# A change to a kernel

A Trainium2 kernel in raw Bass. Each change is traced through the code before it is run; then its result is given, and at the end why.

## The inputs

The reference program's inputs, by name, type and shape:

~~~text
L0_attn_x: float32 [8, 1024, 256]
L0_attn_w_down_q: float32 [128, 256]
L0_attn_w_down_kv: float32 [128, 256]
L0_attn_w_up_q: float32 [1024, 128]
L0_attn_w_up_k: float32 [1024, 128]
L0_attn_w_up_v: float32 [1024, 128]
L0_attn_w_out: float32 [256, 1024]
L0_attn_ln_scale: float32 [256]
L0_attn_ln_bias: float32 [256]
L0_ffn_gate_W: float32 [256, 8]
L0_ffn_W1: float32 [8, 256, 128]
L0_ffn_b1: float32 [8, 128]
L0_ffn_W2: float32 [8, 128, 256]
L0_ffn_b2: float32 [8, 256]
L0_ffn_Ws1: float32 [256, 128]
L0_ffn_bs1: float32 [128]
L0_ffn_Ws2: float32 [128, 256]
L0_ffn_bs2: float32 [256]
L0_ffn_route_scale: float32 []
~~~

## The kernel

This version passes the check below. Parts that the changes do not touch are left out, as marked.

~~~python
import concourse.bass as bass
from concourse import mybir
from contextlib import ExitStack
class Once:
    def __init__(self, eng):
        self.eng, self.seen = eng, {}
    def wait_ge(self, sem, value):
        if self.seen.get(sem.name, 0) < value:
            self.eng.wait_ge(sem, value)
            self.seen[sem.name] = value
class Signal:
    def __init__(self, sem, by=1, begun=0):
        self.sem, self.by, self.at, self.n = sem, by, {}, begun
    def expect(self, keys):
        for key in keys:
            self.n += self.by
            self.at[key if isinstance(key, tuple) else (key,)] = self.n
        return self
    def __call__(self, *key):
        return self.sem, self.at[key]
    def past(self, *key):
        return self.sem, self.at.get(key, 0)
class Banks:
    def __init__(self, n, uses):
        self.of = {use: i % n for i, use in enumerate(uses)}
        self.before = {use: uses[i - n] if i >= n else None for i, use in enumerate(uses)}
def macaron_kernel(nc, a, out):
    fp32, fp32r, bf16 = mybir.dt.float32, mybir.dt.float32r, mybir.dt.bfloat16
    ALU, ACT, AX = mybir.AluOpType, mybir.ActivationFunctionType, mybir.AxisListType
    NB, S, D = 8, 1024, 256
    T = S // 128
    E, H = 8, 128
    NE = E + 1
    G = 2 * E + 1
    GK = 32 + G
    GF0 = 64
    NP = 8
    GP = 2
    NPT = 6
    NAT = 4
    NH = 4
    NX = 3
    EPS = 1e-5
    SCALE = 0.125
    BIG = 3.0e38
    LAG = 3
    AHEAD = 3
    def rows(x, b):
        return x[b * S:(b + 1) * S, :].rearrange("(i p) d -> p i d", p=128)
    x1 = nc.dram_tensor("x1", [NB * S, D], fp32, kind="Internal").ap()
    x2 = nc.dram_tensor("x2", [NB * S, D], fp32, kind="Internal").ap()
    ctx = ExitStack()
    X0 = ctx.enter_context(nc.sbuf_tensor("X0", [128, T, D], fp32))
    Y0 = ctx.enter_context(nc.sbuf_tensor("Y0", [128, T, D], fp32))
    XS = ctx.enter_context(nc.sbuf_tensor("XS", [128, T, D], fp32))
    ident = ctx.enter_context(nc.sbuf_tensor("ident", [128, 128], fp32))
    lns = ctx.enter_context(nc.sbuf_tensor("lns", [128, 4], fp32))
    WD = [ctx.enter_context(nc.sbuf_tensor(x, [128, 2 * 128], fp32)) for x in ("WDq", "WDkv")]
    WU = [ctx.enter_context(nc.sbuf_tensor(x, [128, S], fp32)) for x in ("WQ", "WK")]
    gWp = ctx.enter_context(nc.sbuf_tensor("gWp", [128, 2, 128], fp32r))
    b2s = ctx.enter_context(nc.sbuf_tensor("b2s", [GK, D], fp32r))
    sel, desc = (ctx.enter_context(nc.sbuf_tensor(x, [n, E], fp32)) for x, n in (("sel", 2 * E), ("desc", 128)))
    rsc, b1 = (ctx.enter_context(nc.sbuf_tensor(x, [128, n], fp32)) for x, n in (("rsc", 1), ("b1", NE)))
    ahead = Signal(ctx.enter_context(nc.semaphore("ahead")), 16).expect(range(5))
    def once():
        return [("stats", i) for i in range(4)] + [("spread", 0), None, None] + [("norm", i) for i in range(4)]
    counts = {}
    def ffn(tag, src, dst, second, held):
        with ExitStack() as local:
            def sb(name, shape, dt):
                return local.enter_context(nc.sbuf_tensor(tag + name, shape, dt))
            def sig(name, by=1):
                before = counts.get(name)
                counts[name] = now = Signal(before.sem if before else ctx.enter_context(nc.semaphore("f" + name)), by,
                                            before.n if before else 0)
                return now
            W2h, W2l = sb("W2h", [128, NE * D], fp32r), sb("W2l", [128, NE * D], fp32r)
            W1h, W1l = sb("W1h", [128, NE, 2, H], fp32r), sb("W1l", [128, NE, 2, H], fp32r)
            gWf = sb("gWf", [128, 2 * E], fp32)
            LT = sb("LT", [2 * E, S], fp32)
            GB = [sb(f"GB{i}", [128, E, 512], fp32) for i in range(2)]
            W1f, W2f = (g[:, :, :].rearrange("p e n -> p (e n)")[:, 0:NE * 2 * H] for g in GB)
            b2f = sb("b2f", [GK, D], fp32)
            XB = [X0, XS, sb("XB2", [128, T, D], fp32)]
            XH = [sb(f"XH{i}", [128, 2, S], fp32r) for i in range(2)]
            XL = [sb(f"XL{i}", [128, 2, S], fp32r) for i in range(2)]
            ST, MV, RS = sb("ST", [128, T, 6], fp32), sb("MV", [128, T, 2], fp32), sb("RS", [128, T], fp32)
            HALF = sb("HALF", [128, T], fp32)
            EG, SC = sb("EG", [128, T * E], fp32), sb("SC", [128, T, E], fp32)
# ... lines 90 to 92 left out
            DN, WA, WB = sb("DN", [128, T], fp32), sb("WA", [128, T], fp32), sb("WB", [128, T], fp32)
            GF = sb("GF", [128, T, E], fp32)
            G2 = sb("G2", [128, T, GF0 + E], fp32r)
            GT = [sb(f"GT{i}", [GK, S], fp32r) for i in range(2)]
            GR = [sb(f"GR{i}", [GF0 + E, S], fp32) for i in range(2)]
            GD = [nc.dram_tensor(f"{tag}GD{i}", [E, S], fp32, kind="Internal").ap() for i in range(2)]
            HB = [sb(f"HB{i}", [128, 512], fp32) for i in range(NH)]
            GF32 = [sb(f"GF32{i}", [128, 512], fp32) for i in range(NH)]
            GH = [sb(f"GH{i}", [128, 512], fp32r) for i in range(NH)]
            GL = [sb(f"GL{i}", [128, 512], fp32r) for i in range(NH)]
            PO = local.enter_context(nc.psum_tensor(tag + "PO", [128, 1024], fp32))
            PS = [local.enter_context(nc.psum_tensor(f"{tag}PS{i}", [128, 512], fp32)) for i in range(2)]
            PM = [local.enter_context(nc.psum_tensor(f"{tag}PM{i}", [128, 512], fp32)) for i in range(4)]
            units = [(b, t, e) for b in range(NB) for t in range(2) for e in range(NE)]
            N = len(units)
            last_unit = {b: 18 * b + 17 for b in range(NB)}
            def prepare(b):
                normed = [s and (s[0], b, 0, s[1]) for s in once()] if b or not second else []
                picks = [("pick", b, i) for i in range(8)]
                return (normed + [None] + [("turn", b, t, c) for t in range(2) for c in range(2)] + [None]
                        + [("logit", b, t) for t in range(2)] + [None, ("choose", b)] + picks
                        + [None] * 4 + [("gates", b)])
            def after():
                again = [s and (s[0], NB, r, s[1]) for r in range(2) for s in once()]
                return [None] * (2 * LAG + 2) + [("next", 0), None, None] + again if not second else []
            order, first = [], prepare(0)
# ... lines 119 to 121 left out
            for n in range(N + LAG):
                if n < N:
                    b, t, e = units[n]
                    if t == 0 and e == 0:
                        order += ready
                        ready = prepare(b + 1) if b + 1 < NB else after()
# ... lines 128 to 139 left out
            def named(*names):
                return [step for step in order if step[0] in names]
# ... lines 142 to 149 left out
            dve_w = sig("wd").expect(["w1"])
            stats = sig("stats").expect([s[1:3] for s in named("spread")])
            means = sig("means").expect([s[1:3] for s in named("spread")])
            scales = sig("scales", 2).expect([s[1:3] for s in named("spread")])
            normed = sig("normed").expect([s[1:3] for s in named("norm") if s[3] == 3])
            turned, high, low = (sig(x).expect([s[1:] for s in named("turn")]) for x in ("turned", "high", "low"))
            logits, logit_out = sig("logits").expect(halves), sig("logito").expect(halves)
            lined, sigm, picked = sig("lined").expect(batches), sig("sigm").expect(batches), sig("picked", 26).expect(batches)
            gate_t, gate_out = sig("gatet").expect(halves), sig("gateo", 2).expect(halves)
            landed = [sig(f"gd{t}", 16).expect(batches) for t in range(2)]
            spread = [[sig(f"gb{t}{e}", 16).expect(batches) for e in range(E)] for t in range(2)]
            upped, acted = sig("up").expect(range(N)), sig("acted").expect(range(N))
            gated = sig("gated").expect([n for n in range(N) if units[n][2] < E])
# ... lines 163 to 166 left out
            def gate_ready(n):
                return gated(n) if units[n][2] < E else acted(n)
# ... lines 169 to 172 left out
            def freed(use):
                if use[0] == "turn":
                    return low(*use[1:])
                if use[0] == "up":
                    return acted(use[1])
                if use[0] == "logit":
                    return logit_out(*use[1:])
                if use[0] == "choose":
                    return sigm(use[1])
                return gate_out(use[1], use[2])
            def tensor(pe):
                def take(ring, use):
                    if ring.before[use]:
                        pe.wait_ge(*freed(ring.before[use]))
                    return ring.of[use]
                for step in order:
# ... lines 189 to 239 left out
                    elif name == "down":
# ... lines 241 to 245 left out
                        for i in range(4):
                            o, tok = PO[:, i * D:(i + 1) * D], slice(i * 128, (i + 1) * 128)
                            if n and e == 0 and i % 2 == 0:
                                before = units[n - 1]
                                pe.wait_ge(*added(before[0], before[1], i // 2))
                            pe.eng.matmul(o, GH[n % NH][:, tok], W2h[:, cols], start=e == 0 and i % 2 == 0, stop=False,
                                          skip_group_check=True)
                            pe.eng.matmul(o, GH[n % NH][:, tok], W2l[:, cols], start=False, stop=False, skip_group_check=True)
# ... lines 254 to 319 left out
            def vector(dve):
                def then(ins):
                    ins.then_inc(picked.sem)
                    then.done += 1
                    dve.wait_ge(picked.sem, then.done)
                then.done = picked(0)[1] - 26
                def wide_of(x):
                    return x[:, :].unsqueeze(2).broadcast_to([128, T, E])
                descending = desc[:, :].unsqueeze(1).broadcast_to([128, T, E])
                for step in order:
# ... lines 330 to 335 left out
                    elif name in ("stats", "spread", "norm"):
                        _, b, r, i = step
                        X = Y0 if r else X0 if b == NB else XB[b % NX]
                        if name == "stats":
                            if b == NB:
                                dve.wait_ge(*(normed(NB, 0) if r else fetched(0)))
# ... lines 342 to 345 left out
                            if i == 3:
                                ins.then_inc(stats.sem)
                        elif name == "spread":
                            dve.wait_ge(*stats(b, r))
                            for k in range(T):
                                ins = dve.eng.bn_aggr(MV[:, k, :], ST[:, k, :])
# ... lines 352 to 414 left out
                    elif name == "gate":
                        n = step[1]
                        b, t, e = units[n]
                        if e < E:
                            dve.wait_ge(*acted(n))
                            dve.wait_ge(*spread[t][e](b))
                            dve.wait_ge(*low_h.past(n - NH))
                            dve.eng.tensor_tensor(GF32[n % NH][:, :], HB[n % NH][:, :], GB[t][:, e, :],
# ... lines 423 to 433 left out
            def gpsimd(pool):
# ... lines 435 to 447 left out
                for step in order:
                    name = step[0]
                    if name == "spread":
                        _, b, r, _ = step
                        pool.wait_ge(*means(b, r))
                        pool.eng.tensor_scalar(RS[:, :], MV[:, :, 1], EPS, None, ALU.add).then_inc(scales.sem)
                        pool.wait_ge(scales.sem, scales(b, r)[1] - 1)
                        pool.eng.tensor_tensor(RS[:, :], RS[:, :], HALF[:, :], ALU.pow).then_inc(scales.sem)
                    elif name == "w2":
                        pool.wait_ge(*act_w("w2"))
                        pool.wait_ge(*seconds("w2"))
                        if not second:
                            pool.eng.tensor_tensor(b2s[32:GK, :], b2f[32:GK, :], b2s[32:GK, :], ALU.subtract).then_inc(pool_w.sem)
                            pool.wait_ge(*pool_w("b2"))
                        pool.eng.tensor_tensor(W2l[:, :], W2f, W2h[:, :], ALU.subtract).then_inc(pool_w.sem)
                        pool.wait_ge(*pool_w("w2"))
                    elif name == "split":
                        n = step[1]
                        pool.wait_ge(*high_h(n))
                        pool.wait_ge(*downed.past(n - NH))
                        pool.eng.tensor_tensor(GL[n % NH][:, :], GF32[n % NH][:, :], GH[n % NH][:, :],
                                               ALU.subtract).then_inc(low_h.sem)
            def sync(sp):
                def load(b):
                    sp.wait_ge(*stored[b % NX].past(b - NX))
                    sp.eng.dma_start(XB[b % NX][:, :, :], rows(src, b)).then_inc(loaded[b % NX].sem, 16)
                if not second:
                    load(0)
                    for x, name in ((ident, "ident"), (gWf, "gate"), (sel, "sel"), (rsc, "rs"), (desc, "desc"), (b1, "b1")):
                        sp.eng.dma_start(x[:, :], a[name]).then_inc(small.sem, 16)
                sp.eng.dma_start(W1f, a["W1"]).then_inc(firsts.sem, 16)
                if not second:
                    sp.eng.dma_start(b2f[:, :], a["b2"]).then_inc(seconds.sem, 16)
                sp.eng.dma_start(W2f, a["W2"]).then_inc(seconds.sem, 16)
                for sem, count in held:
                    sp.wait_ge(sem, count)
                for b in range(1, NX):
                    load(b)
                for step in order:
                    name = step[0]
                    if name == "gates":
                        _, b = step
                        for t in range(2):
                            sl = slice(t * 512, (t + 1) * 512)
                            if b == 0:
                                sp.wait_ge(*(pool_w("w2") if t else dve_w("w1")))
                            sp.wait_ge(gate_out.sem, gate_out(b, t)[1] - 1)
                            for e in range(E):
                                sp.wait_ge(*spread[t][e].past(b - 2))
                            sp.eng.dma_start(GD[b % 2][:, sl], GR[b % 2][GF0:GF0 + E, sl]).then_inc(landed[t].sem, 16)
                        for t in range(2):
                            sl = slice(t * 512, (t + 1) * 512)
                            sp.wait_ge(*landed[t](b))
                            for e in range(E):
                                if b:
                                    sp.wait_ge(*gated(18 * (b - 1) + 9 * t + e))
                                line = GD[b % 2][e:e + 1, sl].broadcast_to([128, 512])
                                sp.eng.dma_start(GB[t][:, e, :], line).then_inc(spread[t][e].sem, 16)
                    elif name == "down":
                        b, t, e = units[step[1]]
                        if t == 1 and e == NE - 1:
                            sp.wait_ge(*added(b, 1, 1))
                            sp.eng.dma_start(rows(dst, b), XB[b % NX][:, :, :]).then_inc(stored[b % NX].sem, 16)
                            if b + NX < NB:
                                load(b + NX)
                    elif name == "next":
                        for x, source in ((lns, "ln"), (WD[0], "wdq"), (WD[1], "wdkv"), (WU[0], "wq"), (WU[1], "wk")):
                            sp.eng.dma_start(x[:, :], a[source]).then_inc(ahead.sem, 16)
                        sp.wait_ge(*stored[0](0))
                        sp.wait_ge(*stored[(NB - 2) % NX](NB - 2))
                        sp.eng.dma_start(X0[:, :, :], rows(dst, 0)).then_inc(fetched.sem, 16)
                for b in range(NB - NX, NB - 1 if not second else NB):
                    sp.wait_ge(*stored[b % NX](b))
            launch(tensor, scalar, vector, gpsimd, sync)
            return [stored[(NB - 1) % NX](NB - 1)]
    def launch(tensor, scalar, vector, gpsimd, sync):
        with nc.Block() as block:
            @block.tensor
            def _(eng):
                tensor(Once(eng))
            @block.scalar
            def _(eng):
                scalar(Once(eng))
            @block.vector
            def _(eng):
                vector(Once(eng))
            @block.gpsimd
            def _(eng):
                gpsimd(Once(eng))
            @block.sync
            def _(eng):
                sync(Once(eng))
    def attention(src, dst, held):
        with ExitStack() as local:
            def sb(name, shape, dt):
                return local.enter_context(nc.sbuf_tensor("at" + name, shape, dt))
            def sig(name, by=1):
                return Signal(ctx.enter_context(nc.semaphore("at" + name)), by)
            WV, WO = sb("WV", [128, S], fp32), sb("WO", [128, NP * D], fp32)
            COS, SIN = sb("COS", [128, S], fp32), sb("SIN", [128, S], fp32)
            ones = sb("ones", [128, 64], fp32)
            XB, Y = [X0, XS], Y0
            ST, MV, RS = sb("ST", [128, T, 6], fp32), sb("MV", [128, T, 2], fp32), sb("RS", [128, T], fp32)
            HALF, NG = sb("HALF", [128, T], fp32), sb("NG", [128, T], fp32)
            A, B = sb("A", [128, 2 * T], fp32), sb("B", [128, 2 * T], fp32)
            C = [[sb(f"CQ{i}", [128, S], fp32), sb(f"CKV{i}", [128, S], fp32)] for i in range(2)]
            HT = sb("HT", [128, 2, 512], fp32)
            U = sb("U", [128, 2, S], fp32)
            R = [sb(f"R{i}", [128, 512], fp32) for i in range(2)]
            VT = [sb(f"VT{i}", [128, 512], fp32) for i in range(2)]
            QH, QL, KH, KL = ([sb(f"{x}{i}", [128, S], fp32r) for i in range(2)] for x in ("QH", "QL", "KH", "KL"))
            SH = [sb(f"SH{t}", [128, 2, 512], fp32) for t in range(2)]
            V = [sb(f"V{i}", [128, T, 128], fp32) for i in range(2)]
            PT = [sb(f"PT{i}", [128, 2, 512], fp32) for i in range(NPT)]
            R, VT = R + [PT[1][:, h, :] for h in range(2)], VT + [PT[2][:, h, :] for h in range(2)]
            ACC = [sb(f"ACC{i}", [128, 2, 512], fp32) for i in range(3)]
            RSUM, RQ = [sb(f"RSUM{i}", [128, S], fp32) for i in range(2)], sb("RQ", [128, 2, 16], fp32)
            RI = sb("RI", [128, 16], fp32)
            RD = [nc.dram_tensor(f"atRD{i}", [2, S], fp32, kind="Internal").ap() for i in range(2)]
            AT = sb("AT", [128, NAT, S], fp32)
            NM = sb("NM", [128, 2, 2, 4, 2], fp32)
            MC, ML = sb("MC", [128, 2, 2, 4], fp32), [sb(f"ML{t}", [8, 128], fp32) for t in range(2)]
            MD = [nc.dram_tensor(f"atMD{i}", [2, 2 * 512], fp32, kind="Internal").ap() for i in range(2)]
            PO = local.enter_context(nc.psum_tensor("atPO", [128, 512], fp32))
            PS = [local.enter_context(nc.psum_tensor(f"atPS{i}", [128, 2, 512], fp32)) for i in range(3)]
            OT = local.enter_context(nc.psum_tensor("atOT", [128, 512], fp32))
            HI = [slice(0, 64), slice(64, 128)]
            NN = NB * NP
            PER = 8
            begin, early, late, end = ((0, 0), {}), ((0, 1), {}), ((1, 0), {}), ((1, 1), {})
            def at(table, m, period, *steps):
                (tick, _), steps_of = table
                steps_of.setdefault(2 * (PER * (m - 1) + period) + tick, []).extend(steps)
            TURNS = [(-21, late), (-20, late), (-17, early), (-17, late), (-9, early), (-9, late), (-8, early), (-8, late)]
            for m in range(NN):
                b, p = divmod(m, NP)
                if p == 0:
                    names = ("turn", "latent")
                    uses = [(name, b, t, i) for t in range(2) for name in names for i in range(2)]
                    if b == 0:
                        uses = [(name, b, t, i) for name in names for t in range(2) for i in range(2)]
                    for (period, table), use in zip(TURNS, uses):
                        at(table if b else early, m, period if b else -7, use)
                    if b:
                        for i in range(4):
                            at(end, m, -40 + i, ("stats", b, i))
                        for k in range(T):
                            at(end, m, -33 + k, ("norm", b, k))
                        at(end, m, -36, ("spread", b))
                for k, (i, t) in enumerate(((0, 0), (1, 0), (1, 1), (0, 1))):
                    at(early, m, k - 6, ("raise", m, i, t))
                    at(end, m, k - 5, ("rotate", m, i, t))
                at(end, m, -1, ("high", m, 1))
                at(early, m, 0, ("high", m, 0))
                at(end, m, 0, ("klow", m))
                at(early, m, 1, ("value", m, 0))
                at(end, m, 1, ("qlow", m))
                at(early, m, 6, ("value", m, 1))
                for t in range(2):
                    at(begin, m, 5 + 4 * t, ("minus", m, t))
                    at(late, m, 5 + 4 * t, ("row", m, t))
                    at(early, m, 6 + 4 * t, ("shift", m, t))
                    at(late, m, 14 + 4 * t, ("sum", m, t))
                if m < NN - 1:
                    at(end, m, 19, ("invert", m))
                    at(end, m, 20, ("inverse", m))
                    at(end, m, 21, ("broadcast", m))
                    at(begin, m, 23, ("divide", m, 0), ("divide", m, 1))
                if p % GP == GP - 1:
                    for u, (period, table) in enumerate([(24, early), (24, late), (27, late), (28, late)]):
                        at(table, m, period, ("outward", m, u))
                if p == NP - 1:
                    for u, period in enumerate((25, 26, 28, 30)):
                        at(end, m, period, ("store", b, u))
                        if b + 2 < NB:
                            at(end, m, period + 3 - u // 2, ("load", b + 2, u))
            at(end, NN - 4, 0, ("next", 0))
            for i in range(4):
                at(end, NN - 4, 3 + i, ("stats", NB, i))
            for k in range(T):
                at(end, NN - 4, 10 + k, ("norm", NB, k))
            at(end, NN - 4, 7, ("spread", NB))
            def tile(name, x):
                n, r = divmod(x, 2 * T)
                return [(name, n, r // T, r % T)] if 0 <= n < NN else []
            def most_of(x):
                n, r = divmod(x + 14, 2 * T)
                return [("most", n, r // 2, r % 2)] if 0 <= n < NN else []
            def others_of(x):
                return [step for (tick, _), table in (begin, early, late, end) if tick == x % 2 for step in table.pop(x, [])]
            order = []
            for x in range(-42, 2 * PER * (NN + 4), 3):
                order += tile("score", x) + most_of(x) + tile("fill", x + 2) + tile("score", x + 1)
                order += others_of(x) + tile("attend", x - 1)
                order += [step for step in tile("gather", x - 1) if step[3] % 4 and step[1:3] + (step[3] // 4,) != (NN - 1, 1, 1)]
                order += most_of(x + 1) + tile("score", x + 2) + most_of(x + 2)
                if x % T == T - 1:
                    order += tile("fill", x + 3) + tile("attend", x) + others_of(x + 1) + tile("fill", x + 4) + tile("attend", x + 1)
                else:
                    order += tile("fill", x + 3) + others_of(x + 1) + tile("fill", x + 4) + tile("attend", x) + tile("attend", x + 1)
                order += [step for i in range(2) for step in tile("gather", x + i)
                          if step[3] % 4 and step[1:3] + (step[3] // 4,) != (NN - 1, 1, 1)] + others_of(x + 2)
            assert not any(table for _, table in (begin, early, late, end))
            def events(*names):
                return [step[1:] for step in order if step[0] in names]
            def filler(n, t, j):
                x = (2 * n + t) * T + j
                return 2 if x % 3 == 2 else x % 2
            SEQ = {(0, 0): 0, (1, 0): 1, (1, 1): 2, (0, 1): 3}
            def swap_of(n, i, t):
                at_ = SEQ[i, t]
                before = [x for x, y in SEQ.items() if y == (at_ - 2) % 4][0]
                if n == 0:
                    return at_, None
                if n == 1 and at_ < 2:
                    return at_, (0, *[x for x, y in SEQ.items() if y == at_][0])
                return at_ % 2, (n, *before) if at_ >= 2 else (n - 1, *before)
            heads, halves = [(n,) for n in range(NN)], [(n, t) for n in range(NN) for t in range(2)]
            ups, outs = sig("w1", 16).expect(range(2)), sig("w2", 16).expect(range(2))
            loaded = [sig(f"ld{u}", 16).expect(range(1, NB)) for u in range(4)]
            stored = [sig(f"st{u}", 16).expect(range(NB)) for u in range(4)]
            made = sig("made").expect(range(2))
            stats, means = (sig(x).expect(events("spread")) for x in ("stats", "means"))
            scales = sig("scales").expect([(b, k) for b, in events("spread") for k in range(11 if b < NB else 4)])
            normed = sig("normed").expect(events("spread"))
            fetched = sig("fetched", 16).expect(range(1))
            turned, hidden = (sig(x).expect(events("turn")) for x in ("turned", "hidden"))
            latent, latent_out = (sig(x).expect(events("latent")) for x in ("latent", "latento"))
            raised, raw, cosine = (sig(x).expect(events("raise")) for x in ("raised", "raw", "cosine"))
            swapped = [sig(f"swap{k}", 32).expect([s for s in events("raise") if swap_of(*s)[0] == k]) for k in range(4)]
            rotated = sig("rotated").expect(events("rotate"))
            high = sig("high").expect(events("high"))
            qlow, klow = (sig(x).expect(events(x)) for x in ("qlow", "klow"))
            valued, value_out = (sig(x).expect(events("value")) for x in ("valued", "valueo"))
            most, most_out = (sig(x).expect(events("most")) for x in ("most", "mosto"))
            minus = sig("minus").expect(halves)
            row, row_out = sig("row").expect(halves), sig("rowo").expect(halves)
            written = sig("written", 16).expect(halves)
            shift = [sig(f"shift{t}", 16).expect(heads) for t in range(2)]
            filled = [sig(f"filled{i}").expect([s for s in events("fill") if filler(*s) == i]) for i in range(3)]
            score, grown = (sig(x).expect(events("score")) for x in ("score", "grown"))
            attended, attend_out = sig("attended").expect(events("attend")), sig("attendo").expect(halves)
            gathered = sig("gathered").expect(events("gather"))
            summed, sum_out = sig("sum").expect(halves), sig("sumo").expect(halves)
            columns, inverse, lines = sig("columns", 64).expect(heads), sig("inverse", 2).expect(heads), sig("lines", 32).expect(heads)
            broadcast = sig("broadcast", 32).expect(heads)
            ended = sig("ended").expect([(t, x) for t in range(2) for x in ("inverse", "divided")])
            divided = sig("divided").expect(halves)
            outward, added = (sig(x).expect(events("outward")) for x in ("outward", "added"))
            def group(n):
                return n - n % GP + GP - 1
            def acc(n, t, half):
                return (2 * (2 * n + t) + half) % 3
            def summed_before(n, t, half):
                use = 2 * (2 * n + t) + half - 3
                return summed.past(use // 4, use // 2 % 2)
            def earlier(n, t, j, by):
                k = (2 * n + t) * T + j - by
                return (k // T // 2, k // T % 2, k % T) if k >= 0 else None
            others = [s for s in order if s[0] in ("turn", "latent", "raise", "value", "row", "sum", "outward")]
            first = others[:12]
            assert [s[0] for s in first] == ["turn"] * 4 + ["latent"] * 4 + ["raise"] * 4
            room = {use: PS[i // 2 % 3][:, i % 2, :] for i, use in enumerate(first)}
            other_before = dict(zip(first[6:], first))
            other_before.update(zip(others[13:-4], others[12:]))
            room.update({use: PS[i // 2][:, i % 2, :] for i, use in enumerate(others[-4:])})
            assert others[-4:] == [("outward", NN - 1, u) for u in range(4)]
            def place(use):
                return room.get(use, OT[:, :])
            def buffer(b, t):
                return PT[0] if (b, t) == (0, 1) else HT
            FREED = {"turn": hidden, "latent": latent_out, "raise": cosine, "value": value_out,
                     "row": row_out, "outward": added,
                     "sum": lambda n, t: sum_out(n, t) if n < NN - 1 else ended(t, "inverse")}
            ring = Banks(3, [s for s in order if s[0] in ("score", "most")])
            def tensor(pe):
                def free(use):
                    before = other_before.get(use)
                    if before:
                        pe.wait_ge(*FREED[before[0]](*before[1:]))
                def take(use):
                    before = ring.before[use]
                    if before:
                        pe.wait_ge(*(grown if before[0] == "score" else most_out)(*before[1:]))
                    else:
                        for i in (2 * ring.of[use] + 6, 2 * ring.of[use] + 7):
                            pe.wait_ge(*FREED[first[i][0]](*first[i][1:]))
                    return PS[ring.of[use]]
                for step in order:
                    name = step[0]
                    if name == "turn":
                        _, b, t, c = step
                        free(step)
                        if b:
                            pe.wait_ge(*normed(b))
                        pe.wait_ge(*ahead(4))
                        o = place(step)
                        for i in range(4):
                            ins = pe.eng.transpose(o[:, i * 128:(i + 1) * 128],
                                                   Y[:, 4 * t + i, c * 128:(c + 1) * 128], ident[:, :])
                        ins.then_inc(turned.sem)
                    elif name == "latent":
                        _, b, t, i = step
                        free(step)
                        pe.wait_ge(*hidden(b, t, 1))
                        for c in range(2):
                            ins = pe.eng.matmul(place(step), WD[i][:, c * 128:(c + 1) * 128], buffer(b, t)[:, c, :],
                                                start=c == 0, stop=c == 1)
                        ins.then_inc(latent.sem)
                    elif name == "raise":
                        _, n, i, t = step
                        b, p = divmod(n, NP)
                        free(step)
                        pe.wait_ge(*latent_out(b, 1, 1))
                        pe.wait_ge(*ahead(4))
                        for c in range(2):
                            ins = pe.eng.matmul(place(step)[HI[c], :], WU[i][:, p * 128 + 64 * c:p * 128 + 64 * c + 64],
                                                C[b % 2][i][:, t * 512:(t + 1) * 512], start=True, stop=True)
                        ins.then_inc(raised.sem)
                    elif name == "value":
                        _, n, t = step
                        b, p = divmod(n, NP)
                        free(step)
                        pe.wait_ge(*latent_out(b, 1, 1))
                        pe.wait_ge(*outs(1))
                        for i in range(4):
                            for c in range(2):
                                tok = (4 * t + i) * 128 + 64 * c
                                ins = pe.eng.matmul(OT[HI[c], i * 128:(i + 1) * 128], C[b % 2][1][:, tok:tok + 64],
                                                    WV[:, p * 128:(p + 1) * 128], start=True, stop=True)
                        ins.then_inc(valued.sem)
                    elif name == "most":
                        _, n, q, t = step
                        bank = take(step)
                        pe.wait_ge(*high(n, 1))
                        pe.wait_ge(*high(n, 0))
                        for h in range(2):
                            ins = pe.eng.matmul(bank[:, h, :], QH[n % 2][HI[h], q * 128:(q + 1) * 128],
                                                KH[n % 2][HI[h], t * 512:(t + 1) * 512], start=True, stop=True)
                        ins.then_inc(most.sem)
                    elif name == "row":
                        _, n, t = step
# ... lines 790 to 793 left out
                    elif name == "score":
# ... lines 795 to 802 left out
                        pairs = ((KL[n % 2], QH[n % 2]), (KH[n % 2], QL[n % 2]), (KH[n % 2], QH[n % 2]))
                        for k, (kk, q) in enumerate(pairs):
                            for h in range(2):
                                ins = pe.eng.matmul(bank[:, h, :], kk[HI[h], keys], q[HI[h], sl], start=False, stop=k == 2,
                                                    skip_group_check=True)
                        ins.then_inc(score.sem)
                    elif name == "attend":
                        _, n, t, j = step
                        pe.wait_ge(*value_out(n, j // 4))
                        if j == 0 and (n or t):
                            pe.wait_ge(*(attend_out(n, 0) if t else attend_out(n - 1, 1)))
                        pe.wait_ge(*grown(n, t, j))
# ... lines 815 to 819 left out
                    elif name == "sum":
                        _, n, t = step
                        free(step)
                        pe.wait_ge(*made(1))
                        if n == NN - 1:
                            pe.wait_ge(*gathered(n, t, 3 if t else T - 1))
                            parts = [ACC[acc(n, t, half)] for half in range(2 - t)]
                            if t:
                                pe.wait_ge(*grown(n, t, T - 1))
                                parts += [PT[((2 * n + t) * T + j) % NPT] for j in range(4, T)]
                            for x, part in enumerate(parts):
                                for h in range(2):
                                    ins = pe.eng.matmul(OT[HI[h], :], ones[:, :], part[:, h, :], start=x == 0, stop=x == len(parts) - 1)
# ... lines 833 to 841 left out
                    elif name == "outward":
                        _, n, u = step
                        p = n % NP
                        free(step)
                        if n < NN - 1:
                            pe.wait_ge(*divided(n, u // 2))
                        else:
# ... lines 849 to 860 left out
            def scalar(act):
                for step in order:
                    name = step[0]
                    if name == "norm":
                        _, b, k = step
                        X = X0 if b == NB else XB[b % 2]
# ... lines 867 to 894 left out
                    elif name == "row":
# ... lines 896 to 898 left out
                        act.eng.activation(ML[t][:, :], OT[0:8, 0:128], ACT.Copy).then_inc(row_out.sem)
                    elif name == "fill" and filler(*step[1:]) < 2:
                        _, n, t, j = step
                        before = ring.before[("score", n, t, j)]
# ... lines 903 to 905 left out
                    elif name == "score":
# ... lines 907 to 913 left out
                        act.eng.activation(PT[k % NPT][:, :, :], PS[ring.of[step]][:, :, :], ACT.Exp, scale=SCALE).then_inc(grown.sem)
                    elif name == "attend":
                        _, n, t, j = step
                        if j == T - 1:
# ... lines 918 to 920 left out
                            act.eng.activation(AT[:, n % NAT, t * 512:(t + 1) * 512], PO[:, :], ACT.Copy).then_inc(attend_out.sem)
                    elif name == "sum" and step[1] < NN - 1:
                        _, n, t = step
                        act.wait_ge(*summed(n, t))
                        act.wait_ge(*divided.past(n - 2, t))
                        act.eng.activation(RSUM[n % 2][:, t * 512:(t + 1) * 512], OT[:, :], ACT.Copy).then_inc(sum_out.sem)
            def vector(dve):
                for step in order:
                    name = step[0]
                    if name == "stats":
                        _, b, i = step
                        X = X0 if b == NB else XB[b % 2]
# ... lines 933 to 935 left out
                        if i == 3:
                            ins.then_inc(stats.sem)
                    elif name == "spread":
                        _, b = step
                        dve.wait_ge(*stats(b))
                        dve.wait_ge(*scales.past(b - 1, 10))
                        for k in range(T):
# ... lines 943 to 967 left out
                    elif name == "most":
# ... lines 969 to 971 left out
                        dve.eng.tensor_reduce(NM[:, q // 4, :, q % 4, t], PS[ring.of[step]][:, :, :], AX.X, ALU.max, negate=True).then_inc(most_out.sem)
                    elif name == "fill" and filler(*step[1:]) == 2:
                        _, n, t, j = step
                        before = ring.before[("score", n, t, j)]
# ... lines 976 to 978 left out
                    elif name == "minus":
# ... lines 980 to 982 left out
                        dve.eng.tensor_reduce(MC[:, t, :, :], NM[:, t, :, :, :], AX.X, ALU.min, negate=False).then_inc(minus.sem)
                    elif name == "sum" and step[1] == NN - 1:
                        _, n, t = step
                        sums, o = (x[:, t * 512:(t + 1) * 512] for x in (RSUM[n % 2], AT[:, n % NAT, :]))
# ... lines 987 to 1010 left out
            def gpsimd(pool):
# ... lines 1012 to 1014 left out
                for step in order:
                    name = step[0]
                    if name == "spread":
                        _, b = step
                        one, two = slice(0, T), slice(T, 2 * T)
                        mean, var = MV[:, :, 0], MV[:, :, 1]
                        def then(k, ins):
                            ins.then_inc(scales.sem)
                            pool.wait_ge(*scales(b, k))
# ... lines 1024 to 1053 left out
                    elif name == "klow":
# ... lines 1055 to 1057 left out
                        pool.eng.tensor_tensor(KL[n % 2][:, :], U[:, 1, :], KH[n % 2][:, :], ALU.subtract).then_inc(klow.sem)
                    elif name == "gather":
                        _, n, t, j = step
                        k = (2 * n + t) * T + j
# ... lines 1062 to 1068 left out
            def sync(sp):
                def load(b, u):
                    some = slice(2 * u, 2 * u + 2)
                    sp.wait_ge(*stored[u].past(b - 2))
                    sp.eng.dma_start(XB[b % 2][:, some, :], rows(src, b)[:, some, :]).then_inc(loaded[u].sem, 16)
                for x, name in ((COS, "cos"), (SIN, "sin")):
                    sp.eng.dma_start(x[:, :], a[name]).then_inc(ups.sem, 16)
                for x, name in ((WV, "wv"), (WO, "wo")):
                    sp.eng.dma_start(x[:, :], a[name]).then_inc(outs.sem, 16)
                for sem, count in held:
                    sp.wait_ge(sem, count)
                for u in range(4):
                    load(1, u)
                for step in order:
                    name = step[0]
# ... lines 1084 to 1124 left out
                    elif name == "store":
# ... lines 1126 to 1128 left out
                        sp.eng.dma_start(rows(dst, b)[:, some, :], XB[b % 2][:, some, :]).then_inc(stored[u].sem, 16)
                    elif name == "load":
                        _, b, u = step
                        load(b, u)
                    elif name == "next":
                        for u in range(4):
# ... lines 1135 to 1137 left out
            return [stored[u](NB - 1) for u in range(4)]
    held = ffn("f1", a["x"], x1, False, [])
    held = attention(x1, x2, held)
    ffn("f2", x2, out, True, held)
def _tables(np):
    inv = 1.0 / 10000.0 ** (np.arange(0, 64, 2, dtype=np.float32) / 64)
    freqs = np.outer(np.arange(1024, dtype=np.float32), inv)
    cos = np.concatenate([np.cos(freqs), np.cos(freqs)], -1)[:, ::2]
    sin = np.concatenate([np.sin(freqs), np.sin(freqs)], -1)[:, ::2]
    dim = np.arange(128) % 64 // 2
    sign = np.where(np.arange(128) % 2 == 0, -1.0, 1.0).astype(np.float32)
    return cos[:, dim].T.astype(np.float32), (sin[:, dim].T * sign[:, None]).astype(np.float32)
def kernel(**inputs):
# ... lines 1151 to 1159 left out
    def chunks(w):
        return w.reshape(-1, 128, w.shape[1]).transpose(1, 0, 2).reshape(128, -1)
# ... lines 1162 to 1188 left out
    for name, x in arrays.items():
        x = np.ascontiguousarray(x)
        maps["in_" + name] = x
        args[name] = nc.dram_tensor("in_" + name, x.shape, _mybir.dt.from_np(x.dtype), kind="ExternalInput").ap()
    out = nc.dram_tensor("out_0", (8192, 256), _mybir.dt.float32, kind="ExternalOutput").ap()
# ... lines 1194 to 1197 left out
~~~

## The check

Each version is built for the chip and then run in the instruction-level simulator with its race detector on. The run must end, and the outputs must be finite and agree with the reference within bounds. A version can fail by a data race, a semaphore race, a deadlock, NaN or inf, wrong values, a read of memory that it has not written, or a refusal by the build. The simulator fills memory that was never written with NaN and refuses most reads of bytes that still belong to an earlier tile.

## Change 1, to the kernel above

~~~diff
--- before.py
+++ after.py
@@ -590,10 +590,10 @@
                         at(table if b else early, m, period if b else -7, use)
                     if b:
                         for i in range(4):
-                            at(end, m, -40 + i, ("stats", b, i))
+                            at(end, m, -35 + i, ("stats", b, i))
                         for k in range(T):
-                            at(end, m, -33 + k, ("norm", b, k))
-                        at(end, m, -36, ("spread", b))
+                            at(end, m, -29 + k, ("norm", b, k))
+                        at(end, m, -31, ("spread", b))
                 for k, (i, t) in enumerate(((0, 0), (1, 0), (1, 1), (0, 1))):
                     at(early, m, k - 6, ("raise", m, i, t))
                     at(end, m, k - 5, ("rotate", m, i, t))
@@ -614,13 +614,13 @@
                     at(end, m, 21, ("broadcast", m))
                     at(begin, m, 23, ("divide", m, 0), ("divide", m, 1))
                 if p % GP == GP - 1:
-                    for u, (period, table) in enumerate([(24, early), (24, late), (27, late), (28, late)]):
+                    for u, (period, table) in enumerate([(24, late), (31, early), (31, late), (32, early)]):
                         at(table, m, period, ("outward", m, u))
                 if p == NP - 1:
-                    for u, period in enumerate((25, 26, 28, 30)):
+                    for u, period in enumerate((27, 31, 32, 32)):
                         at(end, m, period, ("store", b, u))
                         if b + 2 < NB:
-                            at(end, m, period + 3 - u // 2, ("load", b + 2, u))
+                            at(end, m, period + 4, ("load", b + 2, u))
             at(end, NN - 4, 0, ("next", 0))
             for i in range(4):
                 at(end, NN - 4, 3 + i, ("stats", NB, i))
@@ -633,20 +633,20 @@
             def most_of(x):
                 n, r = divmod(x + 14, 2 * T)
                 return [("most", n, r // 2, r % 2)] if 0 <= n < NN else []
+            def gathers(attends):
+                return [("gather",) + s[1:] for s in attends if s[3] % 4 and s[1:3] + (s[3] // 4,) != (NN - 1, 1, 1)]
             def others_of(x):
                 return [step for (tick, _), table in (begin, early, late, end) if tick == x % 2 for step in table.pop(x, [])]
-            order = []
+            order, held = [], []
             for x in range(-42, 2 * PER * (NN + 4), 3):
                 order += tile("score", x) + most_of(x) + tile("fill", x + 2) + tile("score", x + 1)
-                order += others_of(x) + tile("attend", x - 1)
-                order += [step for step in tile("gather", x - 1) if step[3] % 4 and step[1:3] + (step[3] // 4,) != (NN - 1, 1, 1)]
+                order += others_of(x) + held + tile("attend", x - 1)
+                order += gathers(held + tile("attend", x - 1))
                 order += most_of(x + 1) + tile("score", x + 2) + most_of(x + 2)
-                if x % T == T - 1:
-                    order += tile("fill", x + 3) + tile("attend", x) + others_of(x + 1) + tile("fill", x + 4) + tile("attend", x + 1)
-                else:
-                    order += tile("fill", x + 3) + others_of(x + 1) + tile("fill", x + 4) + tile("attend", x) + tile("attend", x + 1)
-                order += [step for i in range(2) for step in tile("gather", x + i)
-                          if step[3] % 4 and step[1:3] + (step[3] // 4,) != (NN - 1, 1, 1)] + others_of(x + 2)
+                now, held = tile("attend", x), tile("attend", x + 1)
+                if x % T < T - 1:
+                    now, held = now + held, []
+                order += tile("fill", x + 3) + others_of(x + 1) + tile("fill", x + 4) + now + gathers(now) + others_of(x + 2)
             assert not any(table for _, table in (begin, early, late, end))
             def events(*names):
                 return [step[1:] for step in order if step[0] in names]
~~~

### Trace

1. The diff, in order.
- Hunk 1 moves `stats`, `norm` and `spread` of batches 1 to 7 later. It touches ST, MV, RS, NG, A, B, Y0 and the reads and in-place writes of X0/XS.
- Hunk 2 moves `outward` (reads AT, writes OT or, for the last four, PS halves), `store` (XB to x2) and `load` (x1's next rows into XB).
- Hunk 3 adds the helper `gathers`, replaces `order = []` by `order, held = [], []`, and rewrites where `attend` (PO, PT) and `gather` (PT, ACC) are put. A j = 0 attend can be carried to the next trip through `held`.

2. Hunk 1 timing. A key is 16(m-1) + 2·period + tick, and `end` and `late` have tick 1. For m = 8b the stats land at 16m-85, -83, -81, -79, the spread at 16m-77, and the norms at 16m-73 up to 16m-59. The first turn of that batch is `(-21, late)`, at 16m-57. So stats, spread, norm and turn keep their order, and `pe.wait_ge(*normed(b))` guards Y0. Batch 1 (m = 8) starts at 43, inside the range that begins at -42. Closed.

3. Hunk 2, outward. For odd m the keys become 16m+33, +46, +47, +48. Divide is `begin` 23, at 16m+30, so `divided(n, u // 2)` is produced by earlier steps. Is AT overwritten too early? Outward m reads head m-1 at the latest at 16m+48. Head m+3 takes that slot (NAT = 4) at its attend j = 7, tick 16m+55. The list order is right. The scalar wait there is in lines left out, and the list order at least gives no cycle.

4. Hunk 2, store and load. For m = 8b+7 the stores land at 16m+39, +47, +49, +49, after outwards at +33, +46, +47, +48. The loads land at 16m+47, +55, +57, +57. Each waits on `stored[u].past(b - 2)`, whose store is earlier on the same sync queue. The stats of batch b+2 begin at 16(m+9)-85 = 16m+59, after all four loads. The last store is at 16·63+49 = 1057, below the range end 1088, so the table assertion holds. The step `next` is at 16·59+1 = 945. Batch 6's last store is at 16·55+49 = 929, before it.

5. The assertion on `others`. The first 12 uses belong to batch 0 and head 0, which are not moved. The last four are outwards of head 63 at 1041, 1054, 1055, 1056. The last sum is at 16·63+21 = 1029. Both assertions hold.

6. Hunk 3, attends. First trip, x = -42: every tile is empty. Middle trip, x = 15, where 15 % 8 = 7: `now` = attend 15, `held` = attend 16, which is (1,0,0). Trip x = 18 issues score 18, a `most`, fill 20, score 19, others 18, then attend 16 and attend 17. The order stays 15, 16, 17. Does a score before the held attend need it? Score 19 frees its ring bank through `grown` or `most_out`, and PT slot k % 6 of tile 19 was last used by tile 13, whose attend is already issued. No cycle appears. Last tile: 1023 = 3·341 and 1023 % 8 = 7. It is in `now`, and tile 1024 is empty, so nothing is lost.

7. Gathers. The filter `s[3] % 4` drops j = 0, so the held attend has no gather. The rest sit where they did, before `others_of(x + 2)`. Closed.

8. The new name `held`. Is it free in this scope? The function is `def attention(src, dst, held):`, and the call is `held = attention(x1, x2, held)`, with the list that `ffn` returned: `[stored[(NB - 1) % NX](NB - 1)]`. The diff's `order, held = [], []` and `now, held = ...` rebind that parameter. The nested `sync` reads it when called, after the loop:
`for sem, count in held:`
`    sp.wait_ge(sem, count)`
The last trip is x = 1086, and 1086 % 8 = 6 < 7, so `held` is `[]`. The loop emits no wait at all. The build sees nothing wrong.

9. What did that wait guard? In the first ffn, batch 7 uses XB[7 % 3] = XB[1] = XS. Its final step is `sp.eng.dma_start(rows(dst, b), XB[b % NX][:, :, :]).then_inc(stored[b % NX].sem, 16)`, a DMA that reads all of XS and writes x1 rows of batch 7. The tail loop `range(NB - NX, NB - 1 if not second else NB)` waits for batches 5 and 6 only, leaving 7 to the caller through `held`.

10. What follows on the same queue? The attention's sync issues the COS, SIN, WV and WO loads, then `for u in range(4): load(1, u)`. Its guard is `stored[u].past(-1)`, count 0, for which `Once` emits nothing. The DMA writes `XB[1][:, some, :]`, and here `XB, Y = [X0, XS], Y0`, so the four loads overwrite XS.

11. Does something else order the two? The store waited for `added(7, 1, 1)`, which comes before it, not after. Both DMAs are on the sync queue. The Trainium skill's page on DMA bandwidth and descriptors says that nothing orders DMAs across the 16 engines, that completion is not FIFO per issuing engine, and that only the completion semaphore orders them. An engine join at the end of a Block does not stand in for a wait on that count. So the read of XS by batch 7's store and the write of XS by `load(1, u)` are unordered.

12. A second effect is `load(7, u)`, which later reads x1 rows of batch 7 with no printed wait on the DMA that writes them. It is far later in time.

13. Weighing. The reschedule itself traces clean on the printed lines. The shadowed parameter removes the only printed wait between the first ffn's last store and the reload of XS. That absence does not depend on the schedule, and the accesses come at the start of the attention phase. Wrong values could follow from it, but the race detector should meet the overlap first. The forecast is a data race on XS between two DMAs.

Verdict before the run: it fails with a data race (chance of passing: 4 in 100).

### Result

The version passed the check. It also gave the right result on a Trainium2 chip.

## Why change 1 passed

A near version deadlocked:

~~~text
DeadlockException: Deadlock detected!
simulate(): machine quiescent with 8 timeline(s) still parked — deadlock:
  Core 0: DVE waits for SP, SP waits for DVE.
  Core 0: DVE is stuck at I-31215 (BNStats, kernel.py:935): atld1 (Sem158) is 16 and must be >= 32. SP I-40146 (DMACopy, kernel.py:1073) would add 16, but comes 6 instructions after I-40138, where SP is stuck; 5 more instructions would add to it.
  Core 0: SP is stuck at I-40138 (EventSemaphore, just before kernel.py:1091): atraw (Sem176) is 48 and must be >= 49. DVE I-31219 (TensorTensor, kernel.py:953) would add 1, but comes 3 instructions after I-31215, where DVE is stuck; 207 more instructions would add to it.
[cut]
~~~

From that version to this one:

~~~diff
--- before.py
+++ after.py
@@ -591,8 +591,8 @@
                     if b:
                         for i in range(4):
-                            at(end, m, -40 + i, ("stats", b, i))
+                            at(end, m, -35 + i, ("stats", b, i))
                         for k in range(T):
-                            at(end, m, -33 + k, ("norm", b, k))
-                        at(end, m, -36, ("spread", b))
+                            at(end, m, -29 + k, ("norm", b, k))
+                        at(end, m, -31, ("spread", b))
                 for k, (i, t) in enumerate(((0, 0), (1, 0), (1, 1), (0, 1))):
                     at(early, m, k - 6, ("raise", m, i, t))
~~~

The place that the near version got wrong is the refill of a residual buffer against the statistics that read it. Take b = 0, m = 7. `("load", 2, u)` now falls at keys 159, 167, 169, 169, and `at(end, m, -35 + i, ("stats", b, i))` puts batch 2's statistics at 171, 173, 175, 177, so every load comes first in the shared `order`.

With `-40 + i` the statistics fell at 161, 163, 165, 167. Statistics 1 (163) preceded the first `raise` of head 12 (164), and load 1 came at 167. The message shows this: DVE waits for `atld1` to reach 32, the count of batch 2's load, while SP, before reaching that load, waits for `atraw` 49, which DVE adds 3 instructions after its own wait. The deciding rule comes from the code and the message: each engine walks one list in order, so a load must be listed before its reader where the loading queue first waits for work that the reader's engine does after that read.

The dropped `held` wait is real, yet no race was reported. For XS the order likely comes from the queue: the store's reads and `load(1, u)`'s writes are both on SP's queue, and both span 128 partitions. The Trainium skill's DMA page says a later descriptor's completion there implies the earlier one has finished reading. What the detector or the end of a Block credits is not printed.

The trace in hindsight. Step 11 went wrong. It held that the read of XS by batch 7's store and the write by `load(1, u)` are unordered, citing that nothing orders DMAs across engines, that completion is not FIFO per issuing engine, and that only the completion semaphore orders them. The same page adds that, within one queue of one SDMA engine, the earlier descriptor has finished reading when a later one completes. Both transfers are issued by `sp.eng.dma_start` over 128 partitions, so each partition likely stays on one engine, and this is a write after a read. Step 11 also dismissed the end of the Block without any printed line, and step 13 turned a missing wait into a near certain report.

Step 8 is right: the rebinding removes the wait. Step 12's read of x1 by `load(7, u)` is a read after a write, which that guarantee does not cover. The passing version still has it, but before `load(7, u)` SP waits for `stored[u]` of batch 5, a later 128-partition store on the same queue, and the DMA page says that each engine's increment lands only after every earlier write from that SDMA engine; both runs passed.

Step 4 recounts correctly and closes the near version's fault, but it did not name this as the main risk.

To carry over. When a schedule table moves loads and their readers, compare their keys with the step on which the loading queue itself waits. When a completion wait disappears between two DMAs of one queue, separate a write after a read from a read after a write before forecasting a race.
